# A change to a kernel

A Trainium2 kernel in raw Bass. Each change is traced through the code before it is run; then its result is given, and at the end why.

## The inputs

The reference program's inputs, by name, type and shape:

~~~text
L0_attn_x: float32 [2, 1024, 512]
L0_attn_Wu: float32 [512, 512]
L0_attn_bu: float32 [512]
L0_attn_Wv: float32 [512, 512]
L0_attn_bv: float32 [512]
L0_attn_Wg1: float32 [128, 512]
L0_attn_bg1: float32 [128]
L0_attn_Wg2: float32 [512, 128]
L0_attn_bg2: float32 [512]
L0_attn_conv_w: float32 [512, 1, 3]
L0_attn_conv_b: float32 [512]
L0_ffn_gate_weight: float32 [8, 512]
L0_ffn_wi: float32 [8, 512, 2048]
L0_ffn_wo: float32 [8, 2048, 512]
~~~

## The kernel

This version passes the check below. Parts that the changes do not touch are left out, as marked.

~~~python
from contextlib import ExitStack
import concourse.bass as bass
from concourse import mybir
ALU = mybir.AluOpType
ACT = mybir.ActivationFunctionType
F32 = mybir.dt.float32
F32R = mybir.dt.float32r
BF16 = mybir.dt.bfloat16
I32 = mybir.dt.int32
AX_X = mybir.AxisListType.X
P = 128
BATCH, SEQ, D = 2, 1024, 512
T = BATCH * SEQ
TILES = T // P
DC = D // P
E, INTER = 8, 2048
CAP = 320
SLOTS = E * CAP
CHUNKS = 3
ROWS = [128, 128, 64]
Q = E * CHUNKS
WIDTHS = (192, 240, 272, 288, 304, 320)
NARROW = 2
JOINT = WIDTHS[NARROW - 1]
PLACED = (240, 192, 272, 288, 304, 320)
SECOND = 256
assert JOINT <= SECOND and sorted(PLACED) == list(WIDTHS)
GROUP = 4
GROUPS = TILES // GROUP
GT = GROUP * P
BATCHES = 2
SPLIT = (8, 12)
HALF_B = (12, 14)
VISITED = (2, 6)
MOST = 12
PAIR = 2
PAIRED = TILES // PAIR
RING_T = 8
RING_P = RING_T // PAIR
LT = 4
NW = len(WIDTHS)
CODE = 3
PT = PAIR * P
STRIP = 32
UNIT = 512
UNITS = INTER // UNIT
PAIRS = INTER // 512
HALF = 256
STEPS = INTER // HALF
BLOCK = 256
WARM = 8
WARM_X1 = 14
WARM_RANKS = 7
WARM_LANES = 3
ICS = HALF // P
DH = D // 4
ROW1, WEIGHT, RSTD, SHIFT = range(4)
FACTS = 4
EPS = 1e-5
KB = 1024
def tiles_of(n, b):
    return slice(0, SPLIT[n]) if b == 0 else slice(SPLIT[n], TILES)
GATE0, BU0, BV0, BG20, CB0, BG10, CW0, SMALL = 0, 32, 36, 40, 44, 48, 49, 64
def build_kernel(nc, x, wuT, wvT, wg1T, wg2T, small_in, wi, wo, out):
# ... lines 65 to 67 left out
    x1 = nc.dram_tensor("x1", [T + SLOTS, D], F32, kind="Internal").ap()
    with ExitStack() as ctx:
        base = (nc.sbuf_base + 31) // 32 * 32
        top = [base]
        def at(name, shape, dt, offset):
            return nc.alloc_sbuf_tensor_at(name, shape, dt, offset=offset)
        def size(shape, dt):
            n = 2 if dt is BF16 else 4
            for s in shape[1:]:
                n *= s
            return (n + 31) // 32 * 32
        def put(name, shape, dt):
            t = at(name, shape, dt, top[0])
            top[0] += size(shape, dt)
            return t
# ... lines 83 to 119 left out
        dst = put("dst", [P, Q], I32)
        src_now = put("src_now", [P, 2, CHUNKS], I32)
        dst_now = put("dst_now", [P, 2, CHUNKS], I32)
        facts_now = put("facts_now", [P, 2, CHUNKS, FACTS], F32)
# ... lines 124 to 141 left out
        ffn_top = top[0]
        rows = [at(f"rows{k}", [P, CHUNKS, D], F32, a_xt + 20 * KB + k * size([P, CHUNKS, D], F32)) for k in range(2)]
        dn = at("dn", [P, CHUNKS, D], F32, a_xn)
        raw_u = [at(f"raw_u{k}", [P, DC, D], F32, a_xt + 8 * KB * k) for k in range(2)]
# ... lines 146 to 174 left out
        acc = [ctx.enter_context(nc.psum_tensor(f"acc{k}", [P, 512], F32)) for k in range(4)]
        psH = [ctx.enter_context(nc.psum_tensor(f"psH{k}", [P, 512], F32)) for k in range(2)]
        psT = [ctx.enter_context(nc.psum_tensor(f"psT{k}", [P, 512], F32)) for k in range(2)]
# ... lines 178 to 183 left out
        def sem(name):
            return ctx.enter_context(nc.semaphore(name))
        class Layer:
            def __init__(self, n):
# ... lines 188 to 219 left out
                self.acc_done = sem(f"acc_done{n}")
                self.eoT_sum = sem(f"eoT_sum{n}")
                self.eoT_copied = sem(f"eoT_copied{n}")
                self.tokT_done = sem(f"tokT_done{n}")
                self.dt_hi = sem(f"dt_hi{n}")
# ... lines 225 to 273 left out
        d_addc = sem("d_addc")
        p_uv = sem("p_uv")
        d_addu = sem("d_addu")
        block = ctx.enter_context(nc.Block(no_gpsimd_drain=True))
        TURNED = (acc[0], acc[1], psH[1], psH[0])
        HELD = [(2, psH[1]), (0, psT[0]), (1, psT[1])]
        RING = 1 + 3 * DC
        def i_first(g, c):
            return 1 + RING * g + 3 * c
        def i_gate(g, c):
            return i_first(g, c) + (g == 0 and c == 0)
        def i_u(g, c):
            return i_first(g, c) + (g > 0 or c > 0)
        def i_v(g, c):
            return i_first(g, c) + (3 if c == DC - 1 and g < GROUPS - 1 else 2)
        def i_h(g):
            return i_u(g - 1, DC - 1) + 1 if g else 0
        def convT(g, c):
            return xn[:, GROUP * g + c, :]
        @block.sync
        def _(sp):
            sp.dma_start(small[:, :], small_in).then_inc(small_loaded, 16)
            for j in (0, 2):
                sp.dma_start(xt[:, j, :], x_tiles[:, j, :]).then_inc(x_tile[j], 16)
            for p in range(GROUP // PAIR, PAIRED):
                q = slice(p * PAIR, (p + 1) * PAIR)
                sp.dma_start(xt[:, q, :], x_tiles[:, q, :]).then_inc(x_in[p - GROUP // PAIR], 16)
            def load_wi(s, e, u, k):
                sp.dma_start(raw_wi[k][:, :, :],
                             wi[bass.ds(e, 1), :, u * UNIT:(u + 1) * UNIT]
                             .rearrange("a (c p) i -> p (a c) i", p=P)).then_inc(s.wi_in[k], 16)
            def load_wo(s, e, u, k):
                sp.dma_start(raw_wo[k][:, :, :],
                             wo[bass.ds(e, 1), u * UNIT:(u + 1) * UNIT, :]
                             .rearrange("a (c p) d -> p (a c) d", p=P)).then_inc(s.wo_in[k], 16)
            for n, s in enumerate(layers):
                if n == 1:
                    def keep(g, s=s):
                        sp.wait_ge(d_addu, GROUP * (g + 1))
                        q = slice(g * GROUP, (g + 1) * GROUP)
                        sp.dma_start(out_tiles[:, q, :], xt[:, q, :]).then_inc(s.kept, 16)
                    keep(0)
                    keep(1)
                    sp.wait_ge(d_conv, DC * GROUPS)
                for k in range(2):
                    load_wi(s, 0, k, k)
                for k in range(2):
                    if n == 1:
                        sp.wait_ge(p_uv, GROUP * (GROUPS - 1 + k))
                    load_wo(s, 0, k, k)
                    if n == 1:
                        keep(2 + k)
                def ahead(e, k, s=s):
                    done = e * STEPS + 2 * (k + 1)
                    sp.wait_ge(s.wi_lo, done)
                    load_wi(s, e + (k + 2) // UNITS, (k + 2) % UNITS, k % 2)
                    sp.wait_ge(s.wo_lo, done)
                    load_wo(s, e + (k + 2) // UNITS, (k + 2) % UNITS, k % 2)
                for k in range(CHUNKS):
                    sp.wait_ge(gathered[0][k], 16 * (E // 2) * n + 16)
                for k in range(UNITS):
                    ahead(0, k)
                    if n == 0:
                        q = slice(k * T // UNITS, (k + 1) * T // UNITS)
                        sp.dma_start(x1[q, :], x_rows[q, :]).then_inc(s.kept, 16)
                if n == 0:
                    sp.wait_ge(s.xT_done, TILES)
                    sp.wait_ge(s.var_done, BATCHES)
                    sp.dma_start(raw_u[0][:, :, :], wuT.rearrange("(c p) r -> p c r", p=P)).then_inc(w_raw_in, 16)
                    sp.dma_start(raw_u[1][:, :, :], wvT.rearrange("(c p) r -> p c r", p=P)).then_inc(w_raw_in, 16)
                    sp.dma_start(raw_g1[:, :, :], wg1T.rearrange("(c p) r -> p c r", p=P)).then_inc(w_raw_in, 16)
                    sp.dma_start(raw_g2[:, :], wg2T).then_inc(w_raw_in, 16)
                with sp.Fori(1, E - 1) as e:
                    for k in range(UNITS):
                        ahead(e, k)
                for k in range(UNITS - 2):
                    ahead(E - 1, k)
                if n == 0:
                    sp.wait_ge(uv_lo, 2 * DC)
                    sp.wait_ge(g_lo, 2)
                    sp.wait_ge(s.res_out, 48 * E)
                    x1_tiles = x1[0:T, :].rearrange("(n p) d -> p n d", p=P)
                    for j in (0, 2):
                        sp.dma_start(xt[:, j, :], x1_tiles[:, j, :]).then_inc(x1_tile[j], 16)
                    for g in range(1, GROUPS):
                        q = slice(g * GROUP, (g + 1) * GROUP)
                        sp.dma_start(xt[:, q, :], x1_tiles[:, q, :]).then_inc(x1_in[g - 1], 16)
            sp.wait_ge(layers[1].res_out, 48 * E)
        @block.gpsimd
        def _(pool):
            pool.memset(ones[:, :], 1.0).then_inc(pool_const, 1)
            pool.memset(ident[:, :], 0.0).then_inc(pool_const, 1)
            pool.memset(tri[:, :], 1.0).then_inc(pool_const, 1)
            pool.memset(mean_w[:, :], 1.0 / D).then_inc(pool_const, 1)
            pool.memset(expo[:, :], -0.5).then_inc(pool_const, 1)
            pool.wait_ge(pool_const, 5)
            pool.affine_select(out=ident[:, :], in_=ident[:, :], compare_op=ALU.not_equal, fill=1.0,
                               base=0, pattern=[[-1, P]], channel_multiplier=1).then_inc(pool_const, 1)
            pool.affine_select(out=tri[:, :], in_=tri[:, :], compare_op=ALU.is_ge, fill=0.0,
                               base=0, pattern=[[1, P]], channel_multiplier=-1).then_inc(pool_const, 1)
            pool.iota(desc[:, :, :], [[0, MOST], [-1, E]], base=E, channel_multiplier=0,
                      allow_small_or_imprecise_dtypes=True).then_inc(pool_const, 1)
            pool.iota(facts[:, :, ROW1], [[P, TILES]], base=1, channel_multiplier=1,
                      allow_small_or_imprecise_dtypes=True).then_inc(pool_const, 1)
            pool.iota(lanes[:, :], [[1, P]], base=1, channel_multiplier=0,
                      allow_small_or_imprecise_dtypes=True).then_inc(pool_const, 1)
            pool.iota(places[:, :], [[1, Q]], base=-Q, channel_multiplier=0,
                      allow_small_or_imprecise_dtypes=True).then_inc(pool_const, 1)
            pool.iota(trash[:, :].rearrange("p (e k) -> p e k", e=E), [[CAP, E], [P, CHUNKS]], base=T,
                      channel_multiplier=1, allow_small_or_imprecise_dtypes=True).then_inc(pool_const, 1)
            for k, w in enumerate(WIDTHS[:-1]):
                ins = pool.memset(least[:, :, k:k + 1], float(w))
            ins.then_inc(pool_const, 1)
            def power(g, q, var_sem, rstd_sem):
                pool.wait_ge(var_sem, g + 1)
                pool.tensor_tensor(rstd[:, q], var[:, q], expo[:, q], ALU.pow).then_inc(rstd_sem, 1)
                pool.wait_ge(rstd_sem, 2 * g + 1)
                pool.tensor_tensor(shift[:, q], neg_mean[:, q], rstd[:, q], ALU.mult).then_inc(rstd_sem, 1)
            def spread_facts(b, s):
                pool.wait_ge(s.place_done, b + 1)
                q = tiles_of(layers.index(s), b)
                end = HALF_B[layers.index(s)] if b else q.stop
                for t in range(q.start, end, LT):
                    r = slice(t, min(t + LT, end))
                    each = [P, r.stop - r.start, FACTS, Q]
                    pool.tensor_tensor(at_facts[:, r], at_place[:, r, :].unsqueeze(2).to_broadcast(each),
                                       facts[:, r, :].unsqueeze(3).to_broadcast(each),
                                       ALU.mult).then_inc(s.facts_pool, 1)
            def gather(e, a, source, s):
                pool.wait_ge(s.src_set, e + 1)
                if not isinstance(e, int):
                    pool.sem_inc(may_send, 1)
                for k in range(CHUNKS):
                    pool.indirect_dma_start(rows[a][:, k, :], None, source,
                                            bass.IndirectOffsetOnAxis(ap=src_now[:, a, k:k + 1], axis=0)
                                            ).then_inc(gathered[a][k], 16)
            s0 = layers[0]
            for n, s in enumerate(layers):
                if n == 1:
                    pool.wait_ge(n_var, 1)
                    for c in (0, SEQ + 1):
                        pool.memset(xT[:, :, c:c + 1], 0.0).then_inc(n_pad, 1)
                    for g in range(GROUPS):
                        power(g, slice(g * GROUP, (g + 1) * GROUP), n_var, n_rstd)
                power(0, tiles_of(n, 0), s.var_done, s.rstd_done)
                if n == 0:
                    power(1, tiles_of(n, 1), s.var_done, s.rstd_done)
                spread_facts(0, s)
                if n == 1:
                    power(1, tiles_of(n, 1), s.var_done, s.rstd_done)
                spread_facts(1, s)
                source, target = ((x_rows, x1), (out[0:T, :], out))[n]
                if n == 1:
                    pool.wait_ge(s.kept, 16 * GROUPS)
                gather(0, 0, source, s)
                pool.wait_ge(s.dn_done, CHUNKS)
                gather(1, 1, source, s)
                if n == 0:
                    pool.wait_ge(s.kept, 16 * UNITS)
                def expert(e, a, more, s=s, source=source, target=target):
                    for i, (k, _) in enumerate(HELD):
                        m = ROWS[k]
                        pool.wait_ge(s.out_dve, 3 + 3 * e + i + 1)
                        if not isinstance(e, int):
                            pool.sem_inc(may_send, 1)
                        pool.indirect_dma_start(target[:, :],
                                                bass.IndirectOffsetOnAxis(ap=dst_now[0:m, a, k:k + 1], axis=0),
                                                rows[a][0:m, k, :], None).then_inc(s.res_out, 16)
                    if more:
                        pool.wait_ge(s.res_out, 48 * e + 48)
                        gather(e + 2, a, source, s)
                with pool.Fori(0, E // 2 - 1) as h:
                    for a in range(2):
                        expert(2 * h + a, a, True)
                for a in range(2):
                    expert(E - 2 + a, a, False)
        @block.scalar
        def _(act):
            copy = ACT.Copy
            for j in (1, 3):
                act.dma_start(xt[:, j, :], x_tiles[:, j, :]).then_inc(x_tile[j], 16)
            for n, s in enumerate(layers):
                act.sem_inc(s.gelu_done, ICS)
                def norm(g, rstd_sem, xn_sem, tiles=GROUP):
                    act.wait_ge(rstd_sem, 2 * (g + 1))
                    for t in range(g * GROUP, g * GROUP + tiles):
                        ins = act.activation(xn[:, t, :], xt[:, t, :], ACT.Identity,
                                             bias=shift[:, t:t + 1], scale=rstd[:, t:t + 1])
                    ins.then_inc(xn_sem, 1)
                def copy_tiles(p, s=s):
                    if p >= RING_P:
                        act.wait_ge(s.logits_done, p - RING_P + 1)
                    for t in range(PAIR * p, PAIR * p + PAIR):
                        act.wait_ge(s.xT_done, t + 1)
                        act.activation(xTt[:, t % RING_T, :], psT[t % 2][:, :], copy).then_inc(s.xT_copied, 1)
                def copy_logits(p, s=s):
                    act.wait_ge(s.logits_done, p + 1)
                    if p >= 2:
                        act.wait_ge(s.folded, p - 1)
                    act.activation(lgT[:, p % 2, :], ps_logitT[p % 2], copy).then_inc(s.lgT_copied, 1)
                def exps(b, s=s):
                    act.wait_ge(s.diff_done, b + 1)
                    q = tiles_of(layers.index(s), b)
                    act.activation(sel[:, q], sel[:, q], ACT.Exp).then_inc(s.exp_done, 1)
# ... lines 478 to 503 left out
                def wi_split(e, step, s=s):
                    k = (step // 2) % 2
                    if step % 2 == 0:
                        act.wait_ge(s.wi_in[k], 32 * e + 16 * (step // 4 + 1))
                    act.wait_ge(s.h_ready, ICS * STEPS * e + ICS * (step + 1))
                    act.activation(wih[:, step % 2, :, :],
                                   raw_wi[k][:, :, (step % 2) * HALF:(step % 2 + 1) * HALF],
                                   copy).then_inc(s.wi_hi, 1)
                def wo_split(e, step, s=s):
                    k = (step // 2) % 2
                    if step % 2 == 0:
                        act.wait_ge(s.wo_in[k], 32 * e + 16 * (step // 4 + 1))
                        act.wait_ge(s.mm2a_done, PAIRS * e + step // 2 + 1)
                    else:
                        act.wait_ge(s.acc_done, DC * (PAIRS * e + step // 2 + 1))
                    act.activation(woh[:, step % 2, :, :],
                                   raw_wo[k][:, (step % 2) * ICS:(step % 2 + 1) * ICS, :],
                                   copy).then_inc(s.wo_hi, 1)
                def tokens(e, c, s=s):
                    act.wait_ge(s.tokT_done, DC * e + c + 1)
                    act.activation(dth[:, c, :], TURNED[c][:, 0:CAP], copy).then_inc(s.dt_hi, 1)
                base = 16 * (E // 2) * n
                def norm_rows(e, h, a, k, first=False, s=s, base=base):
                    act.wait_ge(s.now_set, e + 1)
                    act.wait_ge(gathered[a][k], base + 16 * h + 16)
                    if not first:
                        act.wait_ge(s.tokT_done, DC * e)
                    act.activation(dn[:, k, :], rows[a][:, k, :], ACT.Identity,
                                   bias=facts_now[:, a, k, SHIFT:SHIFT + 1],
                                   scale=facts_now[:, a, k, RSTD:RSTD + 1]).then_inc(s.dn_done, 1)
# ... lines 534 to 540 left out
                def gelus(e, step, s=s):
                    act.wait_ge(s.ht_lo, STEPS * e + step + 1)
                    for j in range(ICS):
                        ic = ICS * step + j
                        act.wait_ge(s.h_ready, 2 * ICS + ICS * STEPS * e + ic + 1)
                        act.activation(gel[:, step % 2, j, :], psH[j][:, 0:CAP],
                                       ACT.Gelu).then_inc(s.gelu_done, 1)
                def mixer_weights(i):
                    if i == 0:
                        act.wait_ge(w_raw_in, 64)
                        act.activation(wg1[0][:, :, :], raw_g1[:, :, :], copy).then_inc(g_hi, 1)
                        act.activation(wg2[0][:, :], raw_g2[:, :], copy).then_inc(g_hi, 1)
                    for step in (2 * i, 2 * i + 1):
                        k, c = divmod(step, DC)
                        act.activation((wu, wv)[k][0][:, c, :], raw_u[k][:, c, :], copy).then_inc(uv_hi, 1)
                def expert(h, side, last, s=s):
                    e = 2 * h + side
                    for i in range(PAIRS):
# ... lines 559 to 566 left out
                        if not last:
                            for k in ((), (), (0, 1), (2,))[i]:
                                norm_rows(e + 1, h + side, 1 - side, k)
                        if last and s is layers[0]:
                            mixer_weights(i)
                        if not last or a + 2 < STEPS:
                            wo_split(e, a + 2)
                    for c in range(DC):
                        act.wait_ge(s.acc_done, DC * (PAIRS * e + PAIRS) + c + 1)
                        act.activation(eoT[:, c, :], acc[c][:, 0:CAP], copy).then_inc(s.eoT_copied, 1)
                    if not last:
                        for c in range(DC):
# ... lines 579 to 587 left out
                def place(g):
                    return 1 + (g % 2) * GT
                def round_xT(g, c):
                    act.activation(xTh[g % 2][:, c, :], xT[:, c, place(g):place(g) + GT], copy).then_inc(n_xTh, 1)
                def take_xT(g):
# ... lines 593 to 598 left out
                    for c in range(DC):
                        act.wait_ge(n_T, DC * g + c + 1)
                        act.activation(xT[:, c, place(g):place(g) + GT], psT[c % 2][:, :], copy).then_inc(n_xT, 1)
                        if g == 0 and c % 2 == 0:
                            act.wait_ge(n_xT, c + 1)
                            round_xT(g, c)
# ... lines 605 to 608 left out
                def conv_mid(g):
                    for c in range(DC):
                        act.activation(convT(g, c), xT[:, c, place(g):place(g) + GT], ACT.Identity,
                                       bias=small[:, CB0 + c:CB0 + c + 1],
                                       scale=small[:, CW0 + 3 * c + 1:CW0 + 3 * c + 2]).then_inc(a_conv, 1)
                def relu(g):
                    act.wait_ge(p_ring, i_h(g) + 1)
                    if g >= 1:
                        act.wait_ge(d_hl, g)
                    act.activation(hid[:, :], acc[i_h(g) % 4][:, :], ACT.Relu,
                                   bias=small[:, BG10:BG10 + 1]).then_inc(a_h, 1)
                def glob_hi(i):
                    g, c = divmod(i, DC)
                    act.wait_ge(d_glob, i + 1)
                    if g >= 2:
                        act.wait_ge(p_uv, GROUP * (g - 1))
                    act.activation(glh[:, g % 2, c, :], vg[c % 2][:, :], copy).then_inc(a_glh, 1)
# ... lines 626 to 664 left out
        def _(dve):
            seq = [0]
            def then(ins):
                ins.then_inc(dve_seq, 1)
                seq[0] += 1
            def settle():
                dve.wait_ge(dve_seq, seq[0])
            def lo(out, full, hi):
                return dve.tensor_tensor(out, full, hi.bitcast(F32), ALU.subtract)
            def moments(g, var_sem, loaded):
                for j in range(GROUP):
                    if loaded and (j == 0 or loaded[j] is not loaded[j - 1]):
                        dve.wait_ge(loaded[j], 16)
                    then(dve.bn_stats(stats[:, j, :], xt[:, g * GROUP + j, :]))
                spread(g, var_sem)
            def spread(g, var_sem):
                q = slice(g * GROUP, (g + 1) * GROUP)
                settle()
                for j in range(GROUP):
                    then(dve.bn_aggr(mv[:, g * GROUP + j, :], stats[:, j, :]))
                settle()
                then(dve.tensor_scalar(neg_mean[:, q], mv[:, q, 0], -1.0, None, ALU.mult))
                settle()
                dve.tensor_scalar(var[:, q], mv[:, q, 1], EPS, None, ALU.add).then_inc(var_sem, 1)
            def norm_half(rstd_sem, xn0_sem):
                dve.wait_ge(rstd_sem, 1)
                for t in range(GROUP // 2, GROUP):
                    ins = dve.tensor_scalar(xn[:, t, :], xt[:, t, :], mv[:, t, 0:1], rstd[:, t:t + 1],
                                            ALU.subtract, ALU.mult)
                ins.then_inc(xn0_sem, 1)
            def tile_stats(t, loaded=None):
                if loaded:
                    dve.wait_ge(loaded, 16)
                then(dve.bn_stats(row_stats[:, t, :], xt[:, t, :]))
            def batch_moments(b, s):
                q = tiles_of(layers.index(s), b)
                settle()
                for t in range(q.start, q.stop):
                    then(dve.bn_aggr(mv[:, t, :], row_stats[:, t, :]))
                settle()
                then(dve.tensor_scalar(neg_mean[:, q], mv[:, q, 0], -1.0, None, ALU.mult))
                settle()
                dve.tensor_scalar(var[:, q], mv[:, q, 1], EPS, None, ALU.add).then_inc(s.var_done, 1)
            def choose(b, s):
                if b == 0:
# ... lines 710 to 729 left out
            def place(b, s):
# ... lines 731 to 739 left out
                settle()
                then(dve.tensor_scalar(t8[:, 3, q], t8[:, 2, q], P + 0.5, None, ALU.is_gt))
                then(dve.reciprocal(t8[:, 7, q], t8[:, 6, q]))
                settle()
                then(dve.scalar_tensor_tensor(t8[:, 4, q], t8[:, 2, q], 2 * P + 0.5, t8[:, 3, q], ALU.is_gt, ALU.add))
                then(dve.tensor_scalar(facts[:, q, WEIGHT], t8[:, 7, q], 0.5, None, ALU.mult))
                settle()
                then(dve.scalar_tensor_tensor(t8[:, 5, q], t8[:, 4, q], -float(P), t8[:, 2, q], ALU.mult, ALU.add))
# ... lines 748 to 755 left out
            def lane(u, s):
                q = slice(LT * u, LT * u + LT)
                dve.tensor_tensor(at_lane[:, q, :], lanes[:, :].unsqueeze(1).to_broadcast([P, LT, P]),
                                  t8[:, 5, q].unsqueeze(2).to_broadcast([P, LT, P]), ALU.is_equal
                                  ).then_inc(s.lanes_done, 1)
            def spread_facts(s):
                dve.wait_ge(s.place_done, BATCHES)
                r = slice(HALF_B[layers.index(s)], TILES)
                each = [P, r.stop - r.start, FACTS, Q]
                dve.tensor_tensor(at_facts[:, r], at_place[:, r, :].unsqueeze(2).to_broadcast(each),
                                  facts[:, r, :].unsqueeze(3).to_broadcast(each), ALU.mult).then_inc(s.facts_dve, 1)
            def pack_counts(s):
# ... lines 768 to 773 left out
                then(dve.tensor_reduce(code8[:, :], over_w[:, :, :], AX_X, ALU.add))
                then(dve.tensor_scalar(joint[:, :], ps_taken, JOINT + 0.5, None, ALU.is_lt))
                settle()
                then(dve.tensor_tensor(code8[:, :], code8[:, :], digit[:, :], ALU.mult))
# ... lines 778 to 781 left out
            def tables(s):
                dve.wait_ge(s.tabled, 1)
                dve.tensor_scalar(src_now[:, 0, :], ps_table[:, 0:CHUNKS, ROW1], -1.0, 0.0, ALU.add, ALU.max
                                  ).then_inc(s.src_set, 1)
                dve.tensor_scalar(src_now[:, 1, :], ps_table[:, CHUNKS:2 * CHUNKS, ROW1], -1.0, 0.0, ALU.add, ALU.max
                                  ).then_inc(s.src_set, 1)
                then(dve.tensor_copy(table[:, :, :], ps_table))
# ... lines 789 to 819 left out
            for n, s in enumerate(layers):
                dve.sem_inc(s.ht_lo, 2)
                dve.sem_inc(s.out_dve, 3)
                dve.sem_inc(s.eoT_sum, DC)
                if n == 0:
                    dve.wait_ge(pool_const, 8)
# ... lines 826 to 846 left out
                def wi_split(e, step, s=s):
                    k = (step // 2) % 2
                    dve.wait_ge(s.wi_hi, STEPS * e + step + 1)
                    lo(wil[:, step % 2, :, :], raw_wi[k][:, :, (step % 2) * HALF:(step % 2 + 1) * HALF],
                       wih[:, step % 2, :, :]).then_inc(s.wi_lo, 1)
                def wo_split(e, step, s=s):
                    k = (step // 2) % 2
                    dve.wait_ge(s.wo_hi, STEPS * e + step + 1)
                    lo(wol[:, step % 2, :, :], raw_wo[k][:, (step % 2) * ICS:(step % 2 + 1) * ICS, :],
                       woh[:, step % 2, :, :]).then_inc(s.wo_lo, 1)
                def tokens(e, c, s=s):
                    dve.wait_ge(s.dt_hi, DC * e + c + 1)
                    lo(dtl[:, c, :], TURNED[c][:, 0:CAP], dth[:, c, :]).then_inc(s.dt_lo, 1)
                base = 16 * (E // 2) * n
                def stage(e, h, a, sources, s=s, base=base):
                    for k in range(CHUNKS):
                        dve.wait_ge(gathered[1 - a][k], base + 16 * h + 16 * a + 16)
                    q = bass.ds(CHUNKS * e + CHUNKS, CHUNKS)
                    dve.tensor_copy(dst_now[:, 1 - a, :], dst[:, q])
                    dve.tensor_copy(joint_now[:, 1 - a:2 - a], joint[:, bass.ds(e + 1, 1)])
                    dve.tensor_copy(facts_now[:, 1 - a], table[:, q, :]).then_inc(s.now_set, 1)
                    if sources:
                        dve.tensor_copy(src_now[:, a, :], src[:, bass.ds(CHUNKS * e + 2 * CHUNKS, CHUNKS)]
                                        ).then_inc(s.src_set, 1)
                wi_split(0, 0)
# ... lines 872 to 876 left out
                def hidden_split(e, step, s=s):
                    k = step % 2
                    dve.wait_ge(s.gelu_done, ICS + ICS * (STEPS * e + step + 1))
                    if k == 0:
                        dve.wait_ge(s.mm2a_done, PAIRS * e + step // 2 + 1)
                    else:
                        dve.wait_ge(s.acc_done, DC * (PAIRS * e + step // 2 + 1))
                    dve.tensor_copy(hth[:, k, :, :], gel[:, k, :, :]).then_inc(s.ht_hi, 1)
                    dve.wait_ge(s.ht_hi, STEPS * e + step + 1)
                    lo(htl[:, k, :, :], gel[:, k, :, :], hth[:, k, :, :]).then_inc(s.ht_lo, 1)
                def mixer_weights(i):
                    if i == 0:
                        dve.wait_ge(g_hi, 2)
                        lo(wg1[1][:, :, :], raw_g1[:, :, :], wg1[0][:, :, :]).then_inc(g_lo, 1)
                        lo(wg2[1][:, :], raw_g2[:, :], wg2[0][:, :]).then_inc(g_lo, 1)
                    for step in (2 * i, 2 * i + 1):
                        k, c = divmod(step, DC)
                        dve.wait_ge(uv_hi, step + 1)
                        w = (wu, wv)[k]
                        lo(w[1][:, c, :], raw_u[k][:, c, :], w[0][:, c, :]).then_inc(uv_lo, 1)
                def expert(h, side, last, sources, s=s):
                    e = 2 * h + side
                    for i in range(PAIRS):
# ... lines 900 to 910 left out
                        if not last or b + 2 < STEPS:
                            wi_split(e, b + 2)
                        if i == 2 and not last:
                            stage(e, h, side, sources)
                        if last and s is layers[0]:
                            mixer_weights(i)
                        if a + 2 < STEPS:
                            wo_split(e, a + 2)
                    for c in range(DC):
                        dve.wait_ge(s.acc_done, DC * (PAIRS * e + PAIRS) + c + 1)
                        dve.wait_ge(s.eoT_copied, DC * e + c + 1)
                        dve.scalar_tensor_tensor(eoT[:, c, 0:JOINT], acc[c][:, SECOND:SECOND + JOINT],
                                                 joint_now[:, side:side + 1],
                                                 eoT[:, c, 0:JOINT], ALU.mult, ALU.add).then_inc(s.eoT_sum, 1)
                    if not last:
                        for c in range(DC):
                            tokens(e + 1, c)
                    dve.wait_ge(s.now_set, e + 1)
                    for i, (k, bank) in enumerate(HELD):
                        m = ROWS[k]
                        if last:
                            dve.wait_ge(s.last_T, i + 1)
                        else:
                            dve.wait_ge(s.outT_done, e + 2)
                        out_rows = rows[side][0:m, k, :]
                        dve.scalar_tensor_tensor(out_rows, bank[0:m, :], facts_now[0:m, side, k, WEIGHT:WEIGHT + 1],
                                                 out_rows, ALU.mult, ALU.add).then_inc(s.out_dve, 1)
                        if i == 0 and not last:
                            wo_split(e + 1, 0)
                with dve.Fori(0, E // 2 - 1) as h:
# ... lines 941 to 947 left out
                def column(g):
                    return 1 + (g % 2) * GT
                def xT_lo(g):
                    for c in range(DC):
                        if g == 0 and c % 2 == 1:
                            dve.wait_ge(n_xT, c + 1)
                            dve.tensor_copy(xTh[0][:, c, :], xT[:, c, column(g):column(g) + GT]).then_inc(n_xTd, 1)
                            dve.wait_ge(n_xTd, c // 2 + 1)
                        else:
                            dve.wait_ge(n_xTh, DC // 2 * (g > 0) + DC * max(g - 1, 0) + (c if g else c // 2) + 1)
                        if c == 0 and g >= 2:
                            dve.wait_ge(p_ring, i_v(g - 2, DC - 1) + 1)
                        lo(xTl[g % 2][:, c, :], xT[:, c, column(g):column(g) + GT],
                           xTh[g % 2][:, c, :]).then_inc(n_xTl, 1)
                def split_h(g):
                    dve.wait_ge(a_h, g + 1)
                    dve.tensor_copy(hh[:, :], hid[:, :]).then_inc(d_hh, 1)
                    dve.wait_ge(d_hh, g + 1)
                    lo(hl[:, :], hid[:, :], hh[:, :]).then_inc(d_hl, 1)
                def glob_lo(i):
                    g, c = divmod(i, DC)
                    dve.wait_ge(a_glh, i + 1)
                    lo(gll[:, g % 2, c, :], vg[c % 2][:, :], glh[:, g % 2, c, :]).then_inc(d_gll, 1)
                def adds(w):
                    dve.wait_ge(p_conv, w + 1)
                    dve.tensor_tensor(xt[:, w, :], psT[w % 2][:, :], xt[:, w, :], ALU.add).then_inc(d_addc, 1)
                    dve.wait_ge(p_uv, w + 1)
                    dve.wait_ge(d_addc, w + 1)
                    dve.tensor_tensor(xt[:, w, :], psH[w % 2][:, :], xt[:, w, :], ALU.add).then_inc(d_addu, 1)
                def chain(g, c):
# ... lines 978 to 990 left out
                    if GROUP * (g - 1) + c >= 1:
                        adds(GROUP * (g - 1) + c - 1)
                    if c == DC - 1 and g + 1 < GROUPS:
                        split_h(g + 1)
                    dve.wait_ge(p_ring, i_v(g, c) + 1)
# ... lines 996 to 1003 left out
                def tap(g, k):
                    q = column(g) + k - 1
                    if k == 0:
                        dve.wait_ge(n_pad, 2)
                    else:
                        dve.wait_ge(n_xT, DC * (g + 2 - g % 2))
                    for c in range(DC):
                        dve.wait_ge(d_tap if k else a_conv, DC * g + c + 1)
                        dve.scalar_tensor_tensor(
                            convT(g, c), xT[:, c, q:q + GT],
                            small[:, CW0 + 3 * c + k:CW0 + 3 * c + k + 1], convT(g, c),
                            ALU.mult, ALU.add).then_inc(d_conv if k else d_tap, 1)
                def next_stats(w):
                    dve.wait_ge(d_addu, w + 1)
                    tile_stats(w)
# ... lines 1019 to 1022 left out
                for g in range(GROUPS):
                    more = g + 1 < GROUPS
                    for c in range(DC):
                        chain(g, c)
                        if c == 0 and more:
                            moments(g + 1, n_var, [x1_in[g]] * GROUP)
                        if c == 1:
                            tap(g, 0)
                        if c == 2:
# ... lines 1032 to 1036 left out
                            if not more:
                                tap(g, 2)
                        if c == 3 and more:
                            tap(g, 2)
                glob_lo(DC * GROUPS - 1)
# ... lines 1042 to 1061 left out
        def _(pe):
            def product(out, lhs, rhs, first, last):
                (lh, ll), (rh, rl) = lhs, rhs
                pe.matmul(out, lh, rh, start=first, stop=False)
                pe.matmul(out, lh, rl, start=False, stop=False)
                return pe.matmul(out, ll, rh, start=False, stop=last)
            def onto(bank, w, lhs, both):
                lh, ll = lhs
                if w <= JOINT:
                    pe.matmul(bank.rearrange("p (r q) -> p r q", r=2)[:, :, 0:w], lh, both[:, :, 0:w],
                              start=False, stop=False, skip_group_check=True)
                else:
                    for r in range(2):
                        pe.matmul(bank[:, 0:w], lh, both[:, r, 0:w], start=False, stop=False, skip_group_check=True)
                return pe.matmul(bank[:, 0:w], ll, both[:, 0, 0:w], start=False, stop=False, skip_group_check=True)
            turned = []
            def turn_bank(freed_by, value):
                k = len(turned)
                if k >= 2:
                    pe.wait_ge(*turned[k - 2])
                turned.append((freed_by, value))
                return psT[k % 2]
# ... lines 1084 to 1088 left out
            def warm(times):
                for _ in range(times):
                    pe.matmul(psT[1][:, :], ones[:, :], ones[:, :].unsqueeze(1).to_broadcast([P, DC, P]),
                              start=True, stop=True)
            warm(WARM)
            pe.wait_ge(pool_const, 8)
            def gate_means():
                pe.wait_ge(small_loaded, 16)
                pe.wait_ge(banks_set, 2)
                for c in range(DC):
                    ins = pe.matmul(ps_mean, mean_w[:, :], small[:, GATE0 + c * E:GATE0 + (c + 1) * E],
                                    start=(c == 0), stop=(c == DC - 1))
                ins.then_inc(gates_summed, 1)
            for n, s in enumerate(layers):
# ... lines 1103 to 1105 left out
                def turn(p, s=s):
                    for t in range(PAIR * p, PAIR * p + PAIR):
                        if s is layers[1]:
                            pe.wait_ge(d_addu, t + 1)
                        elif t < GROUP:
                            pe.wait_ge(x_tile[t], 16)
                        else:
                            pe.wait_ge(x_in[p - GROUP // PAIR], 16)
                        to = turn_bank(s.xT_copied, t + 1)
                        for c in range(DC):
                            ins = pe.transpose(to[:, c * P:(c + 1) * P], xt[:, t, c * P:(c + 1) * P], ident[:, :])
                        ins.then_inc(s.xT_done, 1)
# ... lines 1118 to 1134 left out
                def folds(p, s=s, n=n):
                    pe.wait_ge(s.lgT_copied, p + 1)
                    if p == 0 and s is layers[0]:
                        pe.wait_ge(fold_set, 1)
                    b = int(PAIR * p >= SPLIT[n])
                    first = PAIR * p - tiles_of(n, b).start
                    for j in range(PAIR):
                        ins = pe.matmul(ps_logit[b][:, first + j, :], lgT[:, p % 2, j * P:(j + 1) * P], fold[:, :],
                                        start=True, stop=True)
                    ins.then_inc(s.folded, 1)
                def ranks(b, s=s, n=n):
                    q = tiles_of(n, b)
                    m = q.stop - q.start
                    to = ps_rank[b][:, 0:m, :]
                    pe.wait_ge(s.oh_done, b + 1)
                    pe.matmul(to, tri[:, :], ohb[:, q], start=(b == 0), stop=False)
                    for k in range(1, m):
                        ins = pe.matmul(to[:, k:, :], ones[:, :], ohb[:, q.start:q.stop - k, :],
                                        start=False, stop=(k == m - 1))
                    ins.then_inc(s.rank_done, 1)
                def earlier(s=s, n=n):
                    m = TILES - SPLIT[n]
                    pe.wait_ge(s.oh_done, 1)
                    pe.wait_ge(s.lgT_copied, PAIRED)
                    for t in range(SPLIT[n]):
                        pe.matmul(ps_rank[1][:, 0:m, :], ones[:, :], ohb[:, t, :].unsqueeze(1).to_broadcast([P, m, E]),
                                  start=(t == 0), stop=False)
                    for t in range(SPLIT[n]):
                        pe.matmul(ps_taken, ones[:, :], ohb[:, t, :], start=(t == 0), stop=False)
                def take_counts(s=s, n=n):
                    for t in range(SPLIT[n], TILES):
                        ins = pe.matmul(ps_taken, ones[:, :], ohb[:, t, :], start=False, stop=(t == TILES - 1))
                    ins.then_inc(s.rank_done, 1)
                def tabulate(first, end, s=s, n=n):
                    for t in range(first, end):
                        if t % LT == 0:
                            pe.wait_ge(s.lanes_done, t // LT + 1)
                        if t % LT == 0 and t < HALF_B[n]:
                            pe.wait_ge(s.facts_pool, t // LT + 1)
                        if t == HALF_B[n]:
# ... lines 1175 to 1180 left out
                def peek(n=n):
                    done = visits[n]
                    if done:
                        w = PLACED[len(done) - 1]
                        done[-1] = nc.cur_bb
                        pe.br(f"visit_{w}_{n}").branch_hint(marks.pop())
                        nc.switch_bb(f"visited_{w}_{n}", parent=done[-1])
                    if len(done) < VISITED[n]:
                        done.append(None)
                        marks.append(pe.mark_branch_hint_location())
                if n == 0:
# ... lines 1192 to 1217 left out
                def turn_tokens(e, chunks, s=s):
                    pe.wait_ge(s.dn_done, CHUNKS * e + CHUNKS)
                    for c in range(DC):
                        if c < 2:
                            pe.wait_ge(s.eoT_sum, DC * e + c + 1)
                        for k in range(chunks):
                            q = k * P
                            ins = pe.transpose(TURNED[c][:, q:q + P], dn[:, k, c * P:(c + 1) * P], ident[:, :])
                        ins.then_inc(s.tokT_done, 1)
                def clear_acc():
                    for c in range(DC):
                        pe.matmul(acc[c][:, 510:512], ones[:, :], nil[:, :], start=True, stop=True)
                def mm1(e, step, k, w, s=s):
                    pe.wait_ge(s.wi_lo, STEPS * e + step + 1)
                    for j in range(ICS):
                        pe.wait_ge(s.gelu_done, ICS * (STEPS * e + step) + j + 1)
                        if k == 0 and j == 0:
                            pe.wait_ge(s.dt_lo, DC * e + DC)
                        if k == 0 and j == 1:
                            pe.wait_ge(s.out_dve, 3 * e + 1)
                        for c in range(DC):
                            i = slice(j * P, (j + 1) * P)
                            ins = product(psH[j][:, 0:w], (wih[:, k, c, i], wil[:, k, c, i]),
                                          (dth[:, c, 0:w], dtl[:, c, 0:w]), c == 0, c == DC - 1)
                        ins.then_inc(s.h_ready, 1)
                def mm2(e, step, k, w, s=s):
                    pe.wait_ge(s.wo_lo, STEPS * e + step + 1)
                    pe.wait_ge(s.ht_lo, 2 + STEPS * e + step + 1)
                    for c in range(DC):
                        for j in range(ICS):
                            d = slice(c * P, (c + 1) * P)
                            ins = onto(acc[c][:, :], w, (woh[:, k, j, d], wol[:, k, j, d]), ht[:, k, j])
                        if k == 1:
                            ins.then_inc(s.acc_done, 1)
                    if k == 0:
                        ins.then_inc(s.mm2a_done, 1)
                def turn_out(e, s=s):
                    pe.wait_ge(s.out_dve, 3 * e)
                    for c in range(DC):
                        pe.wait_ge(s.eoT_sum, DC * e + c + 1)
                        for k, bank in HELD[1:]:
                            q, m = k * P, ROWS[k]
                            pe.transpose(bank[0:m, c * P:(c + 1) * P], eoT[:, c, q:q + m], ident[:, :])
                def turn_rest(s=s):
                    k, bank = HELD[0]
                    q, m = k * P, ROWS[k]
                    for c in range(DC):
                        ins = pe.transpose(bank[0:m, c * P:(c + 1) * P], eoT[:, c, q:q + m], ident[:, :])
                    ins.then_inc(s.outT_done, 1)
                def turn_last(s=s):
                    pe.wait_ge(s.out_dve, 3 * E)
                    for c in range(DC):
                        pe.wait_ge(s.eoT_sum, DC * E + c + 1)
                        for k, bank in HELD:
                            q, m = k * P, ROWS[k]
                            ins = pe.transpose(bank[0:m, c * P:(c + 1) * P], eoT[:, c, q:q + m], ident[:, :])
                            if c == DC - 1:
                                ins.then_inc(s.last_T, 1)
                def expert(e, w, s=s):
                    pe.wait_ge(s.dt_lo, DC * e + 3)
                    clear_acc()
                    turn_rest()
                    with pe.Fori(0, PAIRS) as i:
                        mm1(e, 2 * i, 0, w)
                        mm1(e, 2 * i + 1, 1, w)
                        mm2(e, 2 * i, 0, w)
                        mm2(e, 2 * i + 1, 1, w)
                def dispatch(what, ks, n=n):
                    pe.br(f"{what}_test_{ks[0]}_{n}")
                    for k in ks:
                        w = WIDTHS[k]
                        with nc.body(f"{what}_test_{k}_{n}", valid_engines=[pe.engine]):
                            if k < ks[-1]:
                                pe.br_lt(width, k + 1, on_true=f"run_{w}_{n}", on_false=f"{what}_test_{k + 1}_{n}")
                            else:
                                pe.br(f"run_{w}_{n}")
                pe.wait_ge(s.taken_done, 1)
                pe.reg_load(codes, code[0:1, 0:1])
                pe.wait_ge(s.wi_lo, 1)
                pe.addr_align(BLOCK, offset=BLOCK - 2, max_nops=0)
                with pe.Fori(0, E) as e:
                    pe.reg_alu(width, codes, 2 ** CODE - 1, ALU.bitwise_and)
                    pe.reg_alu(codes, codes, CODE, ALU.logical_shift_right)
                    head = nc.cur_bb
                    pe.br_lt(width, NARROW, on_true=f"narrow_{n}", on_false=f"wide_{n}")
                    for what, chunks, ks in (("narrow", CHUNKS - 1, range(NARROW)), ("wide", CHUNKS, range(NARROW, NW))):
                        with nc.body(f"{what}_{n}", parent=head, valid_engines=[pe.engine]):
                            turn_tokens(e, chunks)
                            turn_out(e)
                            dispatch(what, ks)
                    nc.switch_bb(f"join_{n}", parent=head)
                turn_last()
                pe.addr_align(BLOCK, offset=BLOCK - 1, max_nops=0)
                pe.br(f"done_{n}")
                over_bb = nc.cur_bb
                for k, w in enumerate(PLACED):
                    with nc.body(f"run_{w}_{n}", parent=head, valid_engines=[pe.engine]):
                        expert(e, w)
                        pe.br(f"join_{n}")
                    if k >= VISITED[n]:
                        continue
                    with nc.body(f"visit_{w}_{n}", parent=visits[n][k], valid_engines=[pe.engine]):
                        pe.addr_align(BLOCK, offset=BLOCK - 1, max_nops=0)
                        pe.br(f"visited_{w}_{n}")
                nc.switch_bb(f"done_{n}", parent=over_bb)
# ... lines 1323 to 1325 left out
                def bank(freed_by, value):
                    u = len(used)
                    if u >= 4:
                        pe.wait_ge(*used[u - 4])
                    used.append((freed_by, value))
                    return acc[u % 4][:, :]
                turned.clear()
                def turn_group(g):
                    pe.wait_ge(n_xn, g + 1)
                    if g == 0:
                        pe.wait_ge(n_xn0, 1)
                    for c in range(DC):
                        to = turn_bank(n_xT, DC * g + c + 1)
                        for j in range(GROUP):
                            ins = pe.transpose(to[:, j * P:(j + 1) * P],
                                               xn[:, GROUP * g + j, c * P:(c + 1) * P], ident[:, :])
                        ins.then_inc(n_T, 1)
                def turn_conv(g, j):
                    if j == 0:
                        pe.wait_ge(d_conv, DC * (g + 1))
                    to = turn_bank(d_addc, GROUP * g + j + 1)
                    for c in range(DC):
                        ins = pe.transpose(to[:, c * P:(c + 1) * P], convT(g, c)[:, j * P:(j + 1) * P],
                                           ident[:, :])
                    ins.then_inc(p_conv, 1)
                def times_wu(g, j):
                    w = GROUP * g + j
                    a = g % 2
                    if j == 0:
                        pe.wait_ge(d_gll, DC * (g + 1))
                    if w >= 2:
                        pe.wait_ge(d_addu, w - 1)
                    q = slice(j * P, (j + 1) * P)
                    for c in range(DC):
                        ins = product(psH[j % 2][:, :], (glh[:, a, c, q], gll[:, a, c, q]),
                                      (wu[0][:, c, :], wu[1][:, c, :]), c == 0, c == DC - 1)
                    ins.then_inc(p_uv, 1)
                def hidden(g):
                    a = g % 2
                    to = bank(a_h, g + 1)
                    for c in range(DC):
                        pe.wait_ge(n_xTl, DC * g + c + 1)
                        ins = product(to, (wg1[0][:, c, :], wg1[1][:, c, :]), (xTh[a][:, c, :], xTl[a][:, c, :]),
                                      c == 0, c == DC - 1)
                    ins.then_inc(p_ring, 1)
                def projection(g, w, c, freed_by):
                    a = g % 2
                    to = bank(freed_by, DC * g + c + 1)
                    r = slice(c * P, (c + 1) * P)
                    for k in range(DC):
                        ins = product(to, (w[0][:, k, r], w[1][:, k, r]), (xTh[a][:, k, :], xTl[a][:, k, :]),
                                      k == 0, k == DC - 1)
                    ins.then_inc(p_ring, 1)
# ... lines 1379 to 1385 left out
                for g in range(GROUPS):
                    more = g + 1 < GROUPS
                    for c in range(DC):
                        if g == 0 and c == 0:
                            projection(g, wu, c, d_ug)
                        if c == 0:
# ... lines 1392 to 1395 left out
                        if g > 0 or c > 0:
                            projection(g, wu, c, d_ug)
                        if c == DC - 1 and more:
                            hidden(g + 1)
                        projection(g, wv, c, d_vg)
                        if not more and c == 0:
                            turn(0, nxt)
                        if c == 2:
# ... lines 1404 to 1438 left out
def kernel(L0_attn_x, L0_attn_Wu, L0_attn_bu, L0_attn_Wv, L0_attn_bv, L0_attn_Wg1, L0_attn_bg1, L0_attn_Wg2,
# ... lines 1440 to 1443 left out
    def cols(v):
        v = np.asarray(v).reshape(np.shape(v)[0] // P, P, -1)
        return v.transpose(1, 0, 2).reshape(P, -1)
# ... lines 1447 to 1466 left out
    for name, a in arrays.items():
        a = np.ascontiguousarray(a)
        sent[f"in_{name}"] = a
        args.append(nc.dram_tensor(f"in_{name}", a.shape, mybir.dt.from_np(a.dtype), kind="ExternalInput").ap())
    out = nc.dram_tensor("out_x", (T + SLOTS, D), F32, kind="ExternalOutput").ap()
# ... lines 1472 to 1474 left out
~~~

## The check

Each version is built for the chip and then run in the instruction-level simulator with its race detector on. The run must end, and the outputs must be finite and agree with the reference within bounds. A version can fail by a data race, a semaphore race, a deadlock, NaN or inf, wrong values, a read of memory that it has not written, or a refusal by the build. The simulator fills memory that was never written with NaN and refuses most reads of bytes that still belong to an earlier tile.

## Change 1, to the kernel above

~~~diff
--- before.py
+++ after.py
@@ -404,8 +404,9 @@
                 if not isinstance(e, int):
                     pool.sem_inc(may_send, 1)
                 for k in range(CHUNKS):
-                    pool.indirect_dma_start(rows[a][:, k, :], None, source,
-                                            bass.IndirectOffsetOnAxis(ap=src_now[:, a, k:k + 1], axis=0)
+                    m = ROWS[k]
+                    pool.indirect_dma_start(rows[a][0:m, k, :], None, source,
+                                            bass.IndirectOffsetOnAxis(ap=src_now[0:m, a, k:k + 1], axis=0)
                                             ).then_inc(gathered[a][k], 16)
             s0 = layers[0]
             for n, s in enumerate(layers):
~~~

### Trace

1. The diff has one hunk, in Pool's `gather`. `m = ROWS[k]` is new. The destination becomes `rows[a][0:m, k, :]` and the index operand becomes `src_now[0:m, a, k:k + 1]`. With `ROWS = [128, 128, 64]`, chunks 0 and 1 are unchanged, while chunk 2 shrinks from 128 to 64 lanes. The semaphore `gathered[a][k]` keeps its increment of 16.

2. Legality of the new form. The scatter in `expert` already uses `dst_now[0:m, a, k:k + 1]` with `rows[a][0:m, k, :]`, so the new gather is its mirror with one index per lane on partitions 0..63. It is a GpSimd-issued indirect DMA between DRAM and SBUF. The Trainium skill's DMA page says that on SWDGE all 16 engines post their +1 whatever the transfer shape. Waits such as `base + 16 * h + 16` therefore still mean a whole gather landed. Chunk 2 receives one increment per use of `a`, as before.

3. Readers of the dropped bytes, lanes 64..127 of chunk 2. DVE's `out_rows = rows[side][0:m, k, :]` stops at 64 for k=2, and so does the scatter. `norm_rows`, however, reads `rows[a][:, k, :]` on all 128 lanes. Does it now read bytes nobody wrote?

4. Addresses. `rows{k}` starts at `a_xt + 20 * KB + k * 6144`. Chunk 2 is 4096 bytes in: rows[0] covers 24..26 KiB of xt and rows[1] covers 30..32 KiB. An xt tile is 512*4 = 2 KiB, so these are xt tiles 12 and 15, each on 128 lanes. Layer 0 loads tiles 4..15 with `xt[:, q, :]`, pairs p=2..7; tile 12 comes with p=6 (x_in[4]) and tile 15 with p=7 (x_in[5]). The bytes are written and finite fp32. `raw_u[0]` and `raw_u[1]` occupy 0..16 KiB and do not touch them. Never-written memory is not met on these printed buffers; left-out allocations are not guessed at.

5. Is that read ordered after the x load? In layer 0, PE's `turn` waits `x_in[p - GROUP // PAIR]` before transposing each tile. Its `xT_done` leads Act to copy the tile, then to logits, `choose`, `place` and `tables`. Pool's gather waits `src_set`, and Act waits `gathered[a][k]` plus `now_set`. The full routing of all 16 tiles precedes the table, so the loads precede the read. `choose` and parts of `place` are left out, but the counts span all tiles: `tabulate` needs them.

6. Layer 1. Tiles 12..15 are reloaded from x1 (`x1_in[2]`), then DVE's `adds` rewrites xt, ending with `d_addu`. `next_stats` waits that, then the stats lead to `place_done` and `src_set`. Pool also waits `kept` at 16*GROUPS. The stale lanes hold finite mixer results, ordered before Act's read.

7. Later writes over those lanes. In layer 0, SP reloads xt after `s.res_out, 48 * E`. The last reads of chunk 2 are for e=6 (rows[0]) and e=7 (rows[1]). Each bumps `dn_done`; PE's `turn_tokens` waits `CHUNKS * e + CHUNKS`, on narrow too, and then come the matmuls, `out_dve`, the scatter and `res_out`. Both reads finish first. Middle trip, e=2: the gather waits `res_out` 48 from expert 0, whose outputs depend on dn of expert 0, so lanes 0..63 are free as before.

8. Values. For k=2, `dn[:, 2, :]` lanes 64..127 now carry stale x times RSTD plus SHIFT from `facts_now`. That scale and bias were already written for all 128 lanes from `table`, and remain finite. Can they reach results? Wide `turn_tokens` writes columns q=256..383 of `TURNED[c]`; lane 64 lands at column 320. Both consumers take `TURNED[c][:, 0:CAP]`, that is 0..319.

9. Stale finite lanes leave columns 256..319 intact. Step 4 and step 6 show x or mixer values there. The matmuls use `dth[:, c, 0:w]` with w up to 320, fully supplied.

10. Second use: rows[0] for e=2,4,6 finds the same xt tile 12 data in lanes 64..127, since DVE writes only 0:64 there. Nothing accumulates.

11. Weighing: no semaphore count changes, the indexed lanes match on both operands, and no fault was traced. The riskiest access is Act's full-lane read in `norm_rows` for chunk 2; the xt loads `xt[:, q, :]` supply its bytes, and `TURNED[c][:, 0:CAP]` discards its result. The forecast is a pass.

Verdict before the run: it passes the check (chance of passing: 86 in 100).

### Result

The version read memory that it had not written, or went out of bounds.

~~~text
RuntimeError: Attempt to read data for sbuf tensor rows0_108 (id: 65) accessed memory that's potentially conflicting with
  - xt_49 (line 73, 
~~~

## Trying a fix

The message, cut after `(line 73,`, says that a read of `rows0_108` (id 65) met bytes still held by `xt_49`; line 73 is the allocating line in `at`. `rows[0]` lies at `a_xt + 20 * KB`, so its chunk 2 is `xt` tile 12. The changed gather claims only lanes 0..63 there, because `ROWS[2]` is 64. Act's `norm_rows` waits for it, then reads `rows[a][:, k, :]` on 128 lanes. Step 4 counted `xt` data as written, but those bytes were never written through `rows0`. The new `[0:m, k, :]` destination set this off. The repair must narrow that read and also PE's transpose of `dn`, whose lanes 64..127 then lose their writer. Columns 320..383 are outside `0:CAP`, so widening the gather again is needless.

~~~diff
--- before.py
+++ after.py
@@ -530,7 +530,8 @@
                     if not first:
                         act.wait_ge(s.tokT_done, DC * e)
-                    act.activation(dn[:, k, :], rows[a][:, k, :], ACT.Identity,
-                                   bias=facts_now[:, a, k, SHIFT:SHIFT + 1],
-                                   scale=facts_now[:, a, k, RSTD:RSTD + 1]).then_inc(s.dn_done, 1)
+                    m = ROWS[k]
+                    act.activation(dn[0:m, k, :], rows[a][0:m, k, :], ACT.Identity,
+                                   bias=facts_now[0:m, a, k, SHIFT:SHIFT + 1],
+                                   scale=facts_now[0:m, a, k, RSTD:RSTD + 1]).then_inc(s.dn_done, 1)
                 wi_split(0, 0)
                 wi_split(0, 1)
@@ -1223,6 +1224,7 @@
                             pe.wait_ge(s.eoT_sum, DC * e + c + 1)
                         for k in range(chunks):
-                            q = k * P
-                            ins = pe.transpose(TURNED[c][:, q:q + P], dn[:, k, c * P:(c + 1) * P], ident[:, :])
+                            q, m = k * P, ROWS[k]
+                            ins = pe.transpose(TURNED[c][:, q:q + m], dn[0:m, k, c * P:(c + 1) * P],
+                                               ident[0:m, 0:m])
                         ins.then_inc(s.tokT_done, 1)
                 def clear_acc():
~~~

Gather, normalisation, transpose, addition and scatter now all stop at `ROWS[k]` lanes, and no semaphore count changes. A 64-lane transpose with `ident[0:m, 0:m]` fills columns 256..319, the end of `0:CAP`. The new risk is that columns 320..383 of `acc[0]` and `acc[1]` are no longer filled, although DVE's `SECOND` read covers them; `acc[2]` and `acc[3]` never had that filling, so an earlier initialisation is likely. A left-out reader of `dn` or `rows` remains possible. A pass is expected. Chance of passing: 83 in 100.

The patched version passed the check.

The run confirms that the refused read is gone and that the outputs, with the 64-lane transpose in the code, are within bounds; the patched version was not run on a chip. The patch cures the fault and adds no wait. The whole narrowed gather stays. The try's "no longer filled" holds only for the transposes of the wide path: at widths up to `JOINT`, `onto` still fills columns 320..383 of every `acc`. The forecast's initialisation of `acc` and its possible other readers were guesses at left-out lines. The two hunks were not tested apart.

## Why change 1 failed

The check refuses most reads of bytes that still belong to an earlier tile, so what decides for Act's read is the name under which each lane was last written, not whether its value is finite. Before the change, the gather into `rows[a][:, k, :]` wrote all 128 lanes under the name `rows`, with `src_now[:, a, k:k + 1]` as indices. That covered the read in `norm_rows`.

On a chip (not run) the printed code shows no harm. The stale lanes hold finite `xt` values. They land in transposed columns 320..383; both `tokens` take `TURNED[c][:, 0:CAP]`, 0..319, and DVE's later read of columns 320..383 in a wide expert is multiplied by a `joint` factor of 0. Each output column of the transpose selects one lane with `ident`, so a stale lane stays out of the other columns. Only the checker objects.

The trace in hindsight. Step 4 went wrong. Step 3 had asked the right question, and step 4 placed the chunks correctly on `xt` tiles 12 and 15. It then said "The bytes are written and finite fp32", which assumed that bytes written under any name satisfy the check. Step 4 had just shown that their owner was `xt`.

Comparing `gather`'s `0:m` with the `:` in `norm_rows`, under the name `rows`, was enough to forecast the refused read. Steps 6 and 10 repeat the slip: step 6 accepts Act's read because the stale lanes hold finite mixer results, and step 10 finds `xt` tile 12 data in those lanes of `rows[0]` and raises no objection. Step 11 credits "the xt loads" with supplying the bytes, which is the refused access itself. Step 9's conclusion that columns 256..319 stay intact holds, but it does not answer the ownership rule. Step 8 does not answer it either, and it misses a later reader: in a wide expert DVE's `acc[c][:, SECOND:SECOND + JOINT]` covers columns 320..383 of `acc[0]` and `acc[1]`, which still hold the transposed stale values. They add zero there because they are finite and the printed `is_lt` test against `JOINT + 0.5` makes the `joint` factor 0 for an expert with more than `JOINT` tokens.

To carry over. When a change narrows the write into a buffer that overlays another tensor, compare its lanes with every remaining read under the same name. Under this checker, finite bytes left by the overlaid tensor do not count as written for most reads, even if the result is later discarded.
